# A change to a kernel

A Trainium2 kernel in raw Bass. Each change is traced through the code before it is run; then its result is given, and at the end why.

## The inputs

From the reference program:

~~~python
kernel_name = 'mk_perceiver_d2_seqx_r8_da69f1'
~~~

The reference program's inputs, by name, type and shape:

~~~text
x: float32 [2, 128, 128]
ctx_1024: float32 [2, 2048, 128]
mask_Bx1xSxS2_ff0: float32 [2, 1, 128, 2048]
L0_xattn_wq: float32 [128, 16, 8]
L0_xattn_wk: float32 [128, 16, 8]
L0_xattn_wv: float32 [128, 16, 8]
L0_xattn_wo: float32 [16, 8, 128]
L0_attn_W_dq: float32 [64, 128]
L0_attn_W_uq: float32 [128, 64]
L0_attn_W_dkv: float32 [64, 128]
L0_attn_W_uk: float32 [128, 64]
L0_attn_W_uv: float32 [128, 64]
L0_attn_W_o: float32 [128, 128]
L0_ffn_W: float32 [8, 128, 128]
L0_ffn_b: float32 [8, 128]
L0_ffn_logits: float32 [8]
L0_ffn_u: float32 [8]
L1_xattn_Wq: float32 [128, 128]
L1_xattn_Wk: float32 [128, 128]
L1_xattn_Wv: float32 [128, 128]
L1_xattn_Wo: float32 [128, 128]
L1_xattn_bo: float32 [128]
L1_attn_attn_w: float32 [384, 128]
L1_attn_attn_b: float32 [384]
L1_attn_out_w: float32 [128, 128]
L1_attn_out_b: float32 [128]
L1_ffn_router_weight: float32 [16, 128]
L1_ffn_e_bias: float32 [16]
L1_ffn_gate_w: float32 [16, 64, 128]
L1_ffn_up_w: float32 [16, 64, 128]
L1_ffn_down_w: float32 [16, 128, 64]
L1_ffn_sh_gate_w: float32 [128, 128]
L1_ffn_sh_up_w: float32 [128, 128]
L1_ffn_sh_down_w: float32 [128, 128]
~~~

## The kernel

This version passes the check below. Parts that the changes do not touch are left out, as marked.

~~~python
from contextlib import ExitStack
import numpy as np
import concourse.bass as bass
from concourse import mybir
F32 = mybir.dt.float32
BF16 = mybir.dt.bfloat16
U16 = mybir.dt.uint16
U32 = mybir.dt.uint32
I32 = mybir.dt.int32
ALU = mybir.AluOpType
ACT = mybir.ActivationFunctionType
AX = mybir.AxisListType
P = 128
B = 2
H = 16
HD = P // H
SK = 2048
NP = H // 2
NN = NP * B
KB = SK // P
PARTS = 3
# ... lines 22 to 26 left out
VP = 32
U = 4
E = 16
FB = E * 64 // P
FB1 = FB + 1
GROUPS = 4
SCALE = float(HD) ** -0.5
BIG = 3.0e38
BIGHALF = 2.0e38
EPS = 1e-5
ROUTED_SCALE = 2.5
# ... lines 38 to 53 stand in the diff
def perceiver_kernel(nc, packA, packB, packC, packR, packM, ffnW, ffnb, mask, ctxT, selq_d, rep_d, out):
    with ExitStack() as ctx:
        def sb(name, shape, dt=F32):
            return ctx.enter_context(nc.sbuf_tensor(name, shape, dt))
        sems = {}
        def S(name):
            if name not in sems:
                sems[name] = ctx.enter_context(nc.semaphore(name))
            return sems[name]
        bank = ctx.enter_context(nc.psum_tensor("bank", [P, 8, 512], F32))
        kscr = nc.dram_tensor("k_scratch", (2, B, PARTS, H, HD, SK), BF16, kind="Internal").ap()
        wA = sb("wA", [P, PK_A_W])
        wB = sb("wB", [P, PK_B_W])
        wC = sb("wC", [64, PK_C_W])
# ... lines 68 to 71 left out
        selq = sb("selq", [P, PARTS * NP * P], BF16)
        rep = sb("rep", [E, FB * P])
        ident_b = sb("ident_b", [P, P], BF16)
        two_ident = sb("two_ident", [P, 2, P])
# ... lines 76 to 78 left out
        kpair = [sb(f"kpair{i}", [P, SK], BF16) for i in range(U)]
        vpair = [sb(f"vpair{i}", [P, KB, VP]) for i in range(2)]
        q_f = sb("q_f", [P, B * P])
# ... lines 82 to 98 left out
        y0 = sb("y0", [P, B])
        yt = sb("yt", [P, B])
# ... lines 101 to 110 stand in the diff
        o_flat = sb("o_flat", [P, B, 512])
        s_mx = sb("s_mx", [P, 8, 4])
        s_rec = sb("s_rec", [P, B, H])
        att = sb("att", [P, B, P])
        attT = sb("attT", [P, B * P])
        w_g = sb("w_g", [P, P])
        w_gT = sb("w_gT", [P, P])
        k_effT = sb("k_effT", [64, P])
        v_eff = sb("v_eff", [64, P])
        wk_eff = sb("wk_eff", [P, P])
        wv_eff = sb("wv_eff", [P, P])
        gum = sb("gum", [1, 64])
# ... lines 123 to 125 left out
        flag_f = sb("flag_f", [P, 2])
        flag_i = sb("flag_i", [1, 1], I32)
        ones_col = sb("ones_col", [P, 1])
# ... lines 129 to 149 left out
        def B_(k, w=P):
            return wB[:, PK_B[k]:PK_B[k] + w]
        def C_(k):
            return wC[:, PK_C[k]:PK_C[k] + P]
        def R_(k, w=P):
            return wR[0:1, PK_R[k]:PK_R[k] + w]
        ident = A_("ident")
        ones_row = R_("ones")
        sel_o = B_("sel_o", 18).rearrange("p (a c) -> p a c", a=2)
        WK = [A_("wk0"), B_("wk1")]
        WV = [A_("wv0"), B_("wv1")]
        WQ = [A_("wq0"), B_("wq1")]
        WO = [A_("wo0"), B_("wo1")]
# ... lines 163 to 171 stand in the diff
            sp.dma_start(wA[:, :], packA).then_inc(S("in_A"), 16)
# ... lines 173 to 185 stand in the diff
                                     kparts[:, kp, b * SK:(b + 1) * SK]).then_inc(S(f"k_stored{b}"), 16)
            def load_k(l, p, b, u):
                for a in range(2):
                    row = a * HOFF
                    for kp in range(PARTS):
                        times = K_TIMES[kp]
                        src = kscr[l, b, kp, bass.ds(p * 2 + a, 1), :, :].rearrange("h d t -> (h d) t")
                        src = src.unsqueeze(0).to_broadcast([times, HD, SK])
                        sp.dma_start(kpair[u][row:row + times * HD, :], src).then_inc(S(f"k_loaded{u}"), 16)
                        row += times * HD
            def cross_k(l):
                for b in range(B):
                    sp.wait_ge(S(f"k_stored{b}"), 16 * PARTS * (l + 1))
                for n in range(3):
# ... lines 200 to 205 stand in the diff
                        load_k(l, i * 2 + (u + 3) // 2, (u + 3) % B, (u + 3) % U)
                sp.wait_ge(S("b_done"), 8 * (NN * l + 12))
                load_k(l, NP - 1, 1, 3)
            store_k(0)
            sp.wait_ge(S("k_ones"), U)
            cross_k(0)
            sp.dma_start(wM[:, :], packM).then_inc(S("in_M"), 16)
            sp.dma_start(rep[:, :], rep_d).then_inc(S("in_M"), 16)
            store_k(1)
            sp.wait_ge(S("idx"), 1)
            idx = sp.value_load(gidx[0:1, 0:1], min_val=0, max_val=7)
            sp.dma_start(wsel[:, :], ffnW[bass.ds(idx, 1), :, :]).then_inc(S("in_sel"), 16)
            sp.dma_start(bsel[:, :], ffnb[bass.ds(idx, 1), :]).then_inc(S("in_sel"), 16)
            cross_k(1)
            sp.wait_ge(S("y_ready"), 2)
            sp.dma_start(out.rearrange("b t d -> t b d"), x).then_inc(S("out_done"), 16)
            sp.wait_ge(S("out_done"), 16)
        @block.gpsimd
        def _(pool):
# ... lines 225 to 237 stand in the diff
            def prep_k(l, c):
                pool.wait_ge(S("k_mid"), 8 * l + c + 1)
                cols = slice(c * 512, (c + 1) * 512)
                pool.tensor_tensor(kparts[:, 2, cols], k_rest[c % 2][:, :], kparts[:, 1, cols], ALU.subtract) \
                    .then_inc(S("k_low"), 1)
            def cross_v(l):
                pool.wait_ge(S("v_copied"), 8 * (l + 1))
# ... lines 245 to 250 left out
                with pool.Fori(0, 4) as i:
                    for u in range(U):
                        W = KB * VW
                        src = vl[:, bass.ds(i * (U * W) + u * W, W)].rearrange("p (k w) -> p k w", w=VW)
                        one(i * U + u, src, u)
            def causal(l):
                for w in range(8):
                    pool.wait_ge(S("s_copied"), 8 * l + w + 1)
                    v = s_sb[:, w, :].rearrange("p (h k) -> p h k", h=4)
# ... lines 260 to 271 stand in the diff
            pool.wait_ge(S("v_pair"), NN)
# ... lines 273 to 285 stand in the diff
            norm("n5")
            for f in range(FB):
                pool.wait_ge(S("f_inner"), f + 1)
                pool.wait_ge(S("f_weight"), f // 2 + 1)
                pool.tensor_tensor(f_h[:, f, :], f_h[:, f, :], f_c[:, f, :], ALU.mult).then_inc(S("f_scaled"), 1)
        @block.scalar
        def _(act):
# ... lines 293 to 298 left out
            def copy(dst, src, scale=1.0):
                return act.activation(dst, src, ACT.Copy, scale=scale)
            def prep_k(l, c):
                k = 8 * l + c
                act.wait_ge(S("k_proj"), k + 1)
                if l and c % 4 == 0:
                    act.wait_ge(S(f"k_stored{c // 4}"), 16 * PARTS)
                copy(kparts[:, 0, c * 512:(c + 1) * 512], bank[:, k_bank(l, c), :]).then_inc(S("k_high"), 1)
            def prep_v(l, c):
                act.wait_ge(S("v_proj"), 8 * l + c + 1)
                b, kb = c // 4, (c % 4) * 4
                copy(v_all[l][:, :, b, kb:kb + 4, 0:16].rearrange("p a k w -> p k a w"),
                     bank[:, v_bank(l, c), :].rearrange("p (k a w) -> p k a w", k=4, a=NP)).then_inc(S("v_copied"), 1)
            def norm(ph):
                act.wait_ge(S(f"{ph}_xnTp"), 1)
                copy(xnT[:, :], bank[:, 0, 0:256]).then_inc(S(f"{ph}_xnT"), 1)
            def query(l):
                act.wait_ge(S("q_proj"), l + 1)
                copy(q_f[:, :], bank[:, 1, 0:256], SCALE).then_inc(S("q_f"), 1)
                act.wait_ge(S("q_f"), l + 1)
                copy(q_parts[:, 0, :], q_f[:, :]).then_inc(S("q_high"), 1)
            def cross(l):
# ... lines 321 to 330 left out
                def take_o(n, u):
                    act.wait_ge(S("pv_done"), n * 4 + (C_PV + 4 * g0))
                    copy(o_sb[(u + 1) % 2][:, :], bank[:, 7, 0:256]).then_inc(S("o_taken"), 1)
# ... lines 334 to 360 left out
                with act.Fori(0, 3) as i:
                    for v in range(1, U + 1):
                        body(i * U + v, v, True, True)
                for v in range(1, U):
                    n = 12 + v
                    body(n, v, n + 3 < NN, n + 1 < NN, n - 14 if n >= 14 else None)
# ... lines 367 to 375 stand in the diff
                copy(v32[:, :, :, 0:HD], bank[:, 3, 0:256].rearrange("p (b h d) -> p b h d", b=B, d=HD)) \
# ... lines 377 to 385 stand in the diff
                    copy(pT[:, w, :], bank[:, w % 2, :]).then_inc(S("p_copied1"), 1)
# ... lines 387 to 394 stand in the diff
                        p_copy(w - 5)
# ... lines 396 to 402 stand in the diff
            act.wait_ge(S("in_R"), 16)
            link(act.activation(gum[:, 0:8], R_("u", 8), ACT.Ln))
            act.activation(gum[:, 8:16], gum[:, 0:8], ACT.Ln, scale=-1.0).then_inc(S("gum_ln"), 1)
            act.wait_ge(S("gum_shift"), 1)
# ... lines 407 to 432 stand in the diff
            norm("n5")
            act.wait_ge(S("r_logits"), 1)
# ... lines 435 to 443 left out
            copy(combT[:, :], bank[0:E, 2, 0:256]).then_inc(S("combT"), 1)
# ... lines 445 to 451 left out
        def _(dve):
# ... lines 453 to 463 left out
            V.memset(ones_col[:, :], 1.0).then_inc(S("exp_done"), C_EXP)
            V.memset(r_gs[:, :, :], -BIG).then_inc(S("o_div"), C_DIV)
# ... lines 466 to 472 stand in the diff
                for b in range(B):
# ... lines 474 to 481 stand in the diff
                link(V.tensor_scalar(yt[:, :], yt[:, :], -0.5, 1.5, ALU.mult, ALU.add))
                link(V.tensor_tensor(rstd[:, :], yt[:, :], y0[:, :], ALU.mult))
# ... lines 484 to 489 stand in the diff
                dve.wait_ge(S("k_high"), k + 1)
                if k >= 2:
                    dve.wait_ge(S("k_low"), k - 1)
                V.tensor_tensor(k_rest[c % 2][:, :], bank[:, k_bank(l, c), :], kparts[:, 0, cols], ALU.subtract) \
                    .then_inc(S("k_rest1"), 1)
                dve.wait_ge(S("k_rest1"), k + 1)
                V.tensor_copy(kparts[:, 1, cols], k_rest[c % 2][:, :]).then_inc(S("k_mid"), 1)
            def query(l):
                dve.wait_ge(S("q_high"), l + 1)
                link(V.tensor_tensor(q_rest[:, :], q_f[:, :], q_parts[:, 0, :], ALU.subtract))
                link(V.tensor_copy(q_parts[:, 1, :], q_rest[:, :]))
                V.tensor_tensor(q_parts[:, 2, :], q_rest[:, :], q_parts[:, 1, :], ALU.subtract) \
                    .then_inc(S("q_split"), 1)
            def cross(l):
# ... lines 504 to 509 left out
                def rows(n, u):
# ... lines 511 to 519 left out
                def divide(n, off, b):
                    ps = bank[:, 6, 256:256 + 18].rearrange("p (a c) -> p a c", a=2)
                    dve.wait_ge(S("o_heads"), n + 16 * l)
                    V.reciprocal(o_rec[:, :], ps[:, :, HD]).then_inc(S("o_rec"), 1)
# ... lines 524 to 537 left out
                for n in range(3):
                    for w in range(4):
                        maxima(n, n, w)
                    if n < 2:
                        rows(n, n)
                with dve.Fori(0, 3) as i:
                    for v in range(1, U + 1):
                        body(i * U + v, v, i, True, True)
                for v in range(1, U):
                    n = 12 + v
# ... lines 548 to 555 stand in the diff
                link(last)
# ... lines 557 to 571 stand in the diff
                        .then_inc(S("s_max"), 1)
                def s_sub(w):
                    dve.wait_ge(S("s_max"), 8 * l + w + 1)
                    v = s_sb[:, w, :].rearrange("p (h k) -> p h k", h=4)
                    V.tensor_tensor(v, v, s_mx[:, w, :].unsqueeze(2).to_broadcast([P, 4, P]), ALU.subtract) \
                        .then_inc(S("s_sub"), 1)
                def p_copy(w):
                    dve.wait_ge(S("p_trans"), 8 * l + w + 1)
                    V.tensor_copy(pT[:, w, :], bank[:, w % 2, :]).then_inc(S("p_copied0"), 1)
# ... lines 581 to 589 stand in the diff
                    dve.wait_ge(S("o_back"), 2 * l + b + 1)
                    o = bank[:, 5 + b, :].rearrange("p (h w) -> p h w", w=VP)
                    link(V.reciprocal(s_rec[:, b, :], o[:, :, HD]))
                    V.tensor_tensor(att[:, b, :].rearrange("p (h d) -> p h d", h=H), o[:, :, 0:HD],
                                    s_rec[:, b, :].unsqueeze(2).to_broadcast([P, H, HD]), ALU.mult) \
                        .then_inc(S("att"), 1)
                dve.wait_ge(S("att"), 2 * l + 2)
                if l == 0:
                    link(V.tensor_tensor(x[:, :, :], att[:, :, :], x[:, :, :], ALU.add))
                else:
                    dve.wait_ge(S("att_out"), 1)
                    link(V.tensor_tensor(x[:, :, :], bank[:, 4, 0:256].rearrange("p (b d) -> p b d", b=B), x[:, :, :],
                                         ALU.add))
            dve.wait_ge(S("in_R"), 16)
# ... lines 604 to 646 stand in the diff
            self_attention(1)
            norm("n5")
            dve.wait_ge(S("r_exp"), 1)
            link(V.tensor_scalar(r_e[:, :, :], r_e[:, :, :], 1.0, None, ALU.add))
            link(V.reciprocal(r_sc[:, :, :], r_e[:, :, :]))
            link(V.tensor_tensor(r_scb[:, :, :], r_sc[:, :, :],
                                 bank[:, 1, 64:64 + E].unsqueeze(1).to_broadcast([P, B, E]), ALU.add))
            g4 = r_scb[:, :, :].rearrange("p b (g k) -> p (b g) k", k=4)
            V.tensor_tensor(r_six[:, :, 0:3], g4[:, :, 0:3], g4[:, :, 1:4], ALU.add)
            V.tensor_tensor(r_six[:, :, 3:5], g4[:, :, 0:2], g4[:, :, 2:4], ALU.add)
            link(V.tensor_tensor(r_six[:, :, 5:6], g4[:, :, 0:1], g4[:, :, 3:4], ALU.add))
# ... lines 658 to 683 left out
            V.tensor_tensor(comb[:, :, :], r_mr2[:, :, :], r_sum[:, :].unsqueeze(2).to_broadcast([P, B, E]),
                            ALU.mult).then_inc(S("comb"), 1)
            for f in range(FB1 + 1):
                if f < FB1:
# ... lines 688 to 690 left out
                    V.scalar_tensor_tensor(f_a[:, f % 2, :], f_t[:, f, :], 1.0, bank[:, 3 + f % 4, 0:256],
                                           ALU.add, ALU.mult).then_inc(S("f_silu"), 1)
                if f:
                    dve.wait_ge(S("f_silu"), f)
                    V.scalar_tensor_tensor(f_h[:, f - 1, :], f_a[:, (f - 1) % 2, :], 0.5,
                                           bank[:, 3 + (f - 1) % 4, 256:512], ALU.mult, ALU.mult) \
                        .then_inc(S("f_inner"), 1)
            for b in range(B):
                dve.wait_ge(S("down_done"), 1)
                V.tensor_tensor(x[:, b, :], bank[:, b, 0:P], x[:, b, :], ALU.add).then_inc(S("y_ready"), 1)
        @block.tensor
        def _(pe):
            T = nc.tensor
            def mm(out_, lhsT, rhs, start=True, stop=True, **kw):
                return T.matmul(out_, lhsT=lhsT, rhs=rhs, start=start, stop=stop, **kw)
            def prep_k(l, c):
# ... lines 707 to 719 stand in the diff
                last.then_inc(S("v_proj"), 1)
            def norm(ph):
                for b in range(B):
                    pe.wait_ge(S(f"{ph}_xn"), b + 1)
                    last = T.transpose(bank[:, 0, b * P:(b + 1) * P], xn[:, b, :], ident)
                last.then_inc(S(f"{ph}_xnTp"), 1)
                pe.wait_ge(S(f"{ph}_xnT"), 1)
            def query(l):
                mm(bank[:, 1, 0:256], WQ[l], xnT[:, :]).then_inc(S("q_proj"), 1)
            def cross(l, masked):
                g0 = NN * l
                def put(p_off, b, done, extra=None):
# ... lines 732 to 737 left out
                    last.then_inc(S(done), 1)
# ... lines 739 to 743 left out
                def a_unit(n, u, w):
                    if w == 0:
                        pe.wait_ge(S("qm_put"), n + (g0 + 1))
                        pe.wait_ge(S(f"k_loaded{u % U}"), (n - u % U) * 24 + 96 * (g0 // U + 1))
# ... lines 748 to 825 left out
                for k in range(4):
# ... lines 827 to 835 left out
                    if k < 3:
                        m, w = ahead[2 * k + 1]
# ... lines 838 to 843 stand in the diff
                for v in range(1, U):
                    n = 12 + v
# ... lines 846 to 848 left out
            def cross_out(l):
                pe.wait_ge(S("o_div"), 16 * (l + 1) + C_DIV)
                pe.wait_ge(S("max_done"), 4 * NN * (l + 1))
                if l == 0:
                    pe.wait_ge(S("k_rest1"), 8 + 3)
                for b in range(B):
# ... lines 855 to 888 stand in the diff
                        pe.wait_ge(S(f"p_copied{w % 2}"), 4 * l + w // 2)
                    for h in range(4):
                        last = T.transpose(bank[:, w % 2, h * P:(h + 1) * P], s_sb[:, w, h * P:(h + 1) * P], ident)
                    last.then_inc(S("p_trans"), 1)
                def values(w):
# ... lines 894 to 900 stand in the diff
                    pe.wait_ge(S("o_flat"), 2 * l + b + 1)
                    for g in range(4):
# ... lines 903 to 914 stand in the diff
                        transposes(w - 4)
                        if w >= 5:
# ... lines 917 to 920 left out
                if l:
                    pe.wait_ge(S("att"), 4)
                    for b in range(B):
                        last = T.transpose(bank[:, 3, b * P:(b + 1) * P], att[:, b, :], ident)
                    last.then_inc(S("attT_p"), 1)
                    pe.wait_ge(S("attT"), 1)
                    for b in range(B):
                        mm(bank[:, 4, b * P:(b + 1) * P], attT[:, b * P:(b + 1) * P], B_("aoT"), stop=False)
                        last = mm(bank[:, 4, b * P:(b + 1) * P], ones_row, R_("bout"), start=False)
                    last.then_inc(S("att_out"), 1)
            pe.wait_ge(S("in_A"), 16)
# ... lines 932 to 955 stand in the diff
            pe.wait_ge(S("m_zero"), 2)
            pe.wait_ge(S("v_copied"), 8)
            pe.wait_ge(S("idents"), 1)
            entries = pe.value_load(flag_i[0:1, 0:1], min_val=0, max_val=P * B * SK)
            with pe.If(entries > 0):
                cross(0, True)
# ... lines 962 to 984 stand in the diff
            cross_out(1)
            norm("n4")
            self_attention(1)
            norm("n5")
            for b in range(B):
                mm(bank[:, 1, b * E:(b + 1) * E], xnT[:, b * P:(b + 1) * P], B_("router", E))
            mm(bank[:, 1, 64:64 + E], ones_row, R_("ebias", E)).then_inc(S("r_logits"), 1)
# ... lines 992 to 1032 left out
def constants():
    one = np.uint16(0x3F80)
    selq = np.zeros((P, PARTS, NP, P), np.uint16)
    for h in range(H):
        for s, (_, qp) in enumerate(SLOTS):
            for d in range(HD):
                selq[h * HD + d, qp, h // 2, (h % 2) * HOFF + s * HD + d] = one
    sel_o = np.zeros((P, 2, 9), np.float32)
    for t in range(4):
        for a in range(2):
            for d in range(HD):
# ... lines 1044 to 1060 stand in the diff
                            f["L0_xattn_wv"].reshape(P, P), f["L0_xattn_wo"].reshape(P, P), ident], axis=1)
    aw = f["L1_attn_attn_w"].reshape(H, 3, HD, P)
    ab = f["L1_attn_attn_b"].reshape(H, 3, HD)
    aq, ak, av = (aw[:, i].reshape(P, P).T for i in range(3))
# ... lines 1065 to 1071 stand in the diff
                            f["L1_ffn_e_bias"], np.ones(P, np.float32)])[None, :]
    down = np.concatenate([f["L1_ffn_down_w"].transpose(0, 2, 1).reshape(E * 64, P), f["L1_ffn_sh_down_w"].T], axis=0)
    packM = np.concatenate([f["L1_ffn_gate_w"].reshape(E * 64, P).T, f["L1_ffn_sh_gate_w"].T,
                            f["L1_ffn_up_w"].reshape(E * 64, P).T, f["L1_ffn_sh_up_w"].T,
                            down.reshape(FB1, P, P).transpose(1, 0, 2).reshape(P, FB1 * P)], axis=1)
    ctxT = f["ctx_1024"].reshape(B * SK, P).T
    ins = dict(packA=packA, packB=packB, packC=packC, packR=packR, packM=packM, ffnW=f["L0_ffn_W"], ffnb=f["L0_ffn_b"],
               mask=f["mask_Bx1xSxS2_ff0"], ctxT=ctxT, selq_d=selq, rep_d=rep)
# ... lines 1080 to 1089 left out
~~~

## The check

Each version is built for the chip and then run in the instruction-level simulator with its race detector on. The run must end, and the outputs must be finite and agree with the reference within bounds. A version can fail by a data race, a semaphore race, a deadlock, NaN or inf, wrong values, a read of memory that it has not written, or a refusal by the build. The simulator fills memory that was never written with NaN and refuses most reads of bytes that still belong to an earlier tile.

## Change 1, to the kernel above

~~~diff
--- before.py
+++ after.py
@@ -38,16 +38,16 @@
 PK_A = dict(x=0, wq0=256, wk0=384, wv0=512, wo0=640, ident=768)
 PK_A_W = 896
 PK_B = dict(wk1=0, wv1=128, wq1=256, wo1=384, w_oT=512, w_uv=640, w_uk=704, aq=768, ak=896, av=1024,
-            aoT=1152, router=1280, hsel=1296, sel_o=1300, bq=1318, bk=1319)
-PK_B_W = 1320
+            aoT=1152, router=1280, hsel=1296, qsel=1300, sel_o=1304, bq=1322, bk=1323)
+PK_B_W = 1324
 PK_C = dict(w_dq=0, w_uqT=128, w_dkv=256)
 PK_C_W = 384
 PK_R = dict(u=0, logits=8, bo1=16, bv=144, bout=272, ebias=400, ones=416)
 PK_R_W = 544
 PK_M = dict(gate=0, up=1152, down=2304)
 PK_M_W = 3456
-K1_BANK = (0, 1, 2, 3, 4, 5, 4, 3)
-K1_UNIT = 2
+K1_BANK = (0, 1, 2, 3, 2, 3, 2, 3)
+SUB_POOL = (1, 3, 5)
 C_EXP = 4
 C_PV = 16
 C_DIV = 2
@@ -101,10 +101,9 @@
         rstd = sb("rstd", [P, B])
         xn = sb("xn", [P, B, P])
         xnT = sb("xnT", [P, B * P])
-        qT = sb("qT", [P, B * P])
-        kT = sb("kT", [P, B * P])
         dead_v = v_all[0][:, :, :, :, :].rearrange("p a b k w -> p (a b k w)")
         kexp = dead_v[:, 0:B * 4 * P].rearrange("p (b j k) -> p b j k", b=B, j=4)
+        qexp = dead_v[:, B * 4 * P + B * H * VP:2 * B * 4 * P + B * H * VP].rearrange("p (b g q) -> p b g q", b=B, g=4)
         v32 = dead_v[:, B * 4 * P:B * 4 * P + B * H * VP].rearrange("p (b h w) -> p b h w", b=B, h=H)
         s_sb = sb("s_sb", [P, 2 * 4, 512])
         pT = mask_s[:, :, :].rearrange("p b (w n) -> p (b w) n", n=512)
@@ -163,9 +162,9 @@
         def r_bank(k):
             return 2 if k % 2 else 7
         def k_bank(l, c):
-            return K1_BANK[c] if l else 6 + c % 2
+            return K1_BANK[c] if l else 4 + c % 4
         def v_bank(l, c):
-            return 7 if l else 4 + c % 2
+            return 7 - c % 2 if l else 2 + c % 2
         block = ctx.enter_context(nc.Block())
         @block.sync
         def _(sp):
@@ -173,13 +172,12 @@
             for c in range(4):
                 sp.dma_start(ctxT_s[:, c * 1024:(c + 1) * 1024], ctxT[:, c * 1024:(c + 1) * 1024]) \
                     .then_inc(S(f"in_ctx{c}"), 16)
-            sp.dma_start(selq[:, :].bitcast(U16), selq_d).then_inc(S("in_selq"), 16)
-            sp.dma_start(wB[:, :], packB).then_inc(S("in_B"), 16)
-            sp.dma_start(wC[:, :], packC).then_inc(S("in_C"), 16)
             for b in range(B):
                 sp.dma_start(mask_s[:, b, :], mask[b, 0, :, :]).then_inc(S("in_mask"), 16)
             def store_k(l):
                 for b in range(B):
+                    if l == 0 and b:
+                        sp.dma_start(selq[:, :].bitcast(U16), selq_d).then_inc(S("in_selq"), 16)
                     sp.wait_ge(S("k_low"), 8 * l + 4 * b + 4)
                     for kp in range(PARTS):
                         sp.dma_start(kscr[l, b, kp, :, :, :],
@@ -200,6 +198,9 @@
                     if l:
                         sp.wait_ge(S("b_done"), 8 * (NN * l + n - 3))
                     load_k(l, n // B, n % B, n)
+                    if l == 0 and n == 1:
+                        sp.dma_start(wB[:, :], packB).then_inc(S("in_B"), 16)
+                        sp.dma_start(wC[:, :], packC).then_inc(S("in_C"), 16)
                 with sp.Fori(0, 3) as i:
                     for u in range(U):
                         sp.wait_ge(S("b_done"), i * 32 + (8 * (NN * l + u) + 1))
@@ -225,13 +226,8 @@
             pool.memset(mhalf[:, :], -0.5).then_inc(S("mhalf"), 1)
             for i in range(2):
                 pool.memset(vpair[i][:, :, :], 0.0).then_inc(S("v_zero"), 1)
-            for i in range(U):
+            for i in range(U // 2):
                 pool.memset(kpair[i][:, :], 1.0).then_inc(S("k_ones"), 1)
-            pool.wait_ge(S("in_A"), 16)
-            pool.tensor_copy(ident_b[:, :], ident)
-            for a in range(2):
-                last = pool.tensor_copy(two_ident[:, a, :], ident)
-            last.then_inc(S("idents"), 1)
             def norm(ph):
                 pool.wait_ge(S(f"{ph}_var"), 1)
                 pool.tensor_tensor(y0[:, :], ve[:, :], mhalf[:, :], ALU.pow).then_inc(S(f"{ph}_y0"), 1)
@@ -260,12 +256,20 @@
                     pool.affine_select(out=v, in_=v, compare_op=ALU.is_ge, fill=(-BIG if l == 0 else -10000.0),
                                        base=0, pattern=[[0, 4], [-1, P]], channel_multiplier=1) \
                         .then_inc(S("s_masked"), 1)
-                    if l == 0 and w == K1_UNIT:
-                        prep_k(1, 7)
+                    if w - 1 in SUB_POOL:
+                        pool.wait_ge(S("s_max"), 8 * l + w)
+                        v = s_sb[:, w - 1, :].rearrange("p (h k) -> p h k", h=4)
+                        pool.tensor_tensor(v, v, s_mx[:, w - 1, :].unsqueeze(2).to_broadcast([P, 4, P]),
+                                           ALU.subtract).then_inc(S("s_sub_pool"), 1)
             pool.wait_ge(S("mhalf"), 1)
             norm("n0")
             for c in range(8):
                 prep_k(0, c)
+            pool.wait_ge(S("in_A"), 16)
+            pool.tensor_copy(ident_b[:, :], ident)
+            for a in range(2):
+                last = pool.tensor_copy(two_ident[:, a, :], ident)
+            last.then_inc(S("idents"), 1)
             cross_v(0)
             for c in range(4):
                 prep_k(1, c)
@@ -273,13 +277,14 @@
             pool.memset(v32, 0.0).then_inc(S("v32_zero"), 1)
             pool.wait_ge(S("v32_zero"), 1)
             pool.memset(v32[:, :, :, HD:HD + 1], 1.0).then_inc(S("v32_ones"), 1)
+            norm("n1")
+            causal(0)
+            norm("n2")
             for c in range(4, 6):
                 prep_k(1, c)
-            norm("n1")
-            prep_k(1, 6)
-            causal(0)
-            norm("n2")
             norm("n3")
+            for c in range(6, 8):
+                prep_k(1, c)
             cross_v(1)
             norm("n4")
             causal(1)
@@ -367,9 +372,6 @@
                 take_o(NN, 0)
                 act.wait_ge(S("oT_p"), l + 1)
                 copy(oT[:, :], bank[:, 0, 0:256]).then_inc(S("oT"), 1)
-                if l == 0:
-                    for c in range(4, 7):
-                        prep_k(1, c)
             def self_attention(l):
                 act.wait_ge(S("v_self"), l + 1)
                 act.wait_ge(S("v32_ones"), 1)
@@ -377,9 +379,13 @@
                     .then_inc(S("v32"), 1)
                 def s_copy(w):
                     act.wait_ge(S("s_done"), 8 * l + w + 1)
-                    copy(s_sb[:, w, :], bank[:, 4 + w % 4, :]).then_inc(S("s_copied"), 1)
+                    copy(s_sb[:, w, :], bank[:, 4 + w % 3, :]).then_inc(S("s_copied"), 1)
                 def s_exp(w):
-                    act.wait_ge(S("s_sub"), 8 * l + w + 1)
+                    done = sum(k in SUB_POOL for k in range(w + 1))
+                    if w in SUB_POOL:
+                        act.wait_ge(S("s_sub_pool"), len(SUB_POOL) * l + done)
+                    else:
+                        act.wait_ge(S("s_sub"), (8 - len(SUB_POOL)) * l + w + 1 - done)
                     act.activation(s_sb[:, w, :], s_sb[:, w, :], ACT.Exp).then_inc(S("s_exp"), 1)
                 def p_copy(w):
                     act.wait_ge(S("p_trans"), 8 * l + w + 1)
@@ -387,8 +393,6 @@
                 for w in range(8 + 6):
                     if w < 8:
                         s_copy(w)
-                    if l == 0 and w == K1_UNIT:
-                        prep_k(1, 7)
                     if 3 <= w < 11:
                         s_exp(w - 3)
                     if w >= 6 and w % 2 == 0:
@@ -396,7 +400,7 @@
                     if w in (10, 13):
                         b = w // 13
                         act.wait_ge(S("pv_self"), 8 * l + 4 * b + 4)
-                        copy(o_flat[:, b, :], bank[:, 2 + 2 * b, :]).then_inc(S("o_flat"), 1)
+                        copy(o_flat[:, b, :], bank[:, 2 + b, :]).then_inc(S("o_flat"), 1)
                 if l:
                     act.wait_ge(S("attT_p"), 1)
                     copy(attT[:, :], bank[:, 3, 0:256]).then_inc(S("attT"), 1)
@@ -407,26 +411,33 @@
             act.activation(gum[:, 24:32], gum[:, 16:24], ACT.Exp).then_inc(S("gum_exp"), 1)
             act.wait_ge(S("gum_sum"), 1)
             act.activation(gum[:, 33:34], gum[:, 32:33], ACT.Ln).then_inc(S("gum_lse"), 1)
-            for c in range(2):
+            prep_k(0, 0)
+            norm("n0")
+            for c in range(1, 4):
                 prep_k(0, c)
-            norm("n0")
             query(0)
-            for c in range(2, 8):
+            for c in range(4, 8):
                 prep_k(0, c)
             for c in range(8):
                 prep_v(0, c)
             cross(0)
+            for c in range(2):
+                prep_v(1, c)
             norm("n1")
             self_attention(0)
-            for c in range(3):
+            for c in range(4, 6):
+                prep_k(1, c)
+            for c in range(2, 4):
                 prep_v(1, c)
             norm("n2")
-            for c in range(3, 6):
+            for c in range(6, 8):
+                prep_k(1, c)
+            for c in range(4, 6):
                 prep_v(1, c)
             norm("n3")
+            query(1)
             for c in range(6, 8):
                 prep_v(1, c)
-            query(1)
             cross(1)
             norm("n4")
             self_attention(1)
@@ -466,7 +477,18 @@
             V.memset(r_top[:, :, :], BIG)
             V.memset(r_top4[:, :, :], BIG).then_inc(S("pv_done"), C_PV)
             dve.wait_ge(S("pv_done"), C_PV)
-            def norm(ph, between=()):
+            def fold(step):
+                dve.wait_ge(S(f"fold{step}"), 1)
+                if step == 1:
+                    V.tensor_copy(w_g[:, :], bank[:, 4, 0:P])
+                    V.tensor_copy(w_gT[:, :], bank[:, 4, P:2 * P])
+                    V.tensor_copy(v_eff[:, :], bank[0:64, 4, 2 * P:3 * P]).then_inc(S("fold1_c"), 1)
+                elif step == 2:
+                    V.tensor_copy(wv_eff[:, :], bank[:, 5, 0:P])
+                    V.tensor_copy(k_effT[:, :], bank[0:64, 5, P:2 * P]).then_inc(S("fold2_c"), 1)
+                else:
+                    V.tensor_copy(wk_eff[:, :], bank[:, 4, 0:P]).then_inc(S("fold3_c"), 1)
+            def norm(ph, before=None, after=None):
                 for b in range(B):
                     last = V.bn_stats(st[:, b, :], x[:, b, :])
                 link(last)
@@ -474,8 +496,8 @@
                     last = V.bn_aggr(mv[:, b, :], st[:, b, :])
                 link(last)
                 V.tensor_scalar(ve[:, :], mv[:, :, 1], EPS, None, ALU.add).then_inc(S(f"{ph}_var"), 1)
-                for c in between:
-                    prep_k(1, c)
+                if before:
+                    before()
                 dve.wait_ge(S(f"{ph}_y0"), 1)
                 link(V.tensor_tensor(yt[:, :], y0[:, :], y0[:, :], ALU.mult))
                 link(V.tensor_tensor(yt[:, :], yt[:, :], ve[:, :], ALU.mult))
@@ -484,6 +506,8 @@
                 for b in range(B):
                     V.tensor_scalar(xn[:, b, :], x[:, b, :], mv[:, b, 0:1], rstd[:, b:b + 1],
                                     ALU.subtract, ALU.mult).then_inc(S(f"{ph}_xn"), 1)
+                if after:
+                    after()
             def prep_k(l, c):
                 k = 8 * l + c
                 cols = slice(c * 512, (c + 1) * 512)
@@ -548,8 +572,7 @@
                     body(n, v, 3, n + 2 < NN, n + 1 < NN, n - 14 if n >= 14 else None)
                 divide(NN, 16 * (NP - 1), 1)
                 if l == 0:
-                    for c in range(4, 6):
-                        prep_k(1, c)
+                    fold(1)
                 for b in range(B):
                     dve.wait_ge(S("o_out"), 2 * l + b + 1)
                     last = V.tensor_tensor(x[:, b, :], bank[:, 1 + b, 0:P], x[:, b, :], ALU.add)
@@ -557,15 +580,16 @@
             def self_attention(l):
                 bk, bq = (B_("bk", 1), B_("bq", 1)) if l else (0.0, 0.0)
                 for b in range(B):
+                    dve.wait_ge(S("q_self"), l + 1)
+                    q = bank[:, 1, b * P:(b + 1) * P].unsqueeze(1).to_broadcast([P, 4, P])
+                    V.scalar_tensor_tensor(qexp[:, b, :, :], q, bq,
+                                           B_("qsel", 4).unsqueeze(2).to_broadcast([P, 4, P]), ALU.add, ALU.mult) \
+                        .then_inc(S("qexp"), 1)
                     dve.wait_ge(S("k_self"), l + 1)
-                    V.scalar_tensor_tensor(kexp[:, b, :, :],
-                                           bank[:, 2, b * P:(b + 1) * P].unsqueeze(1).to_broadcast([P, 4, P]), bk,
+                    k = bank[:, 2, b * P:(b + 1) * P].unsqueeze(1).to_broadcast([P, 4, P])
+                    V.scalar_tensor_tensor(kexp[:, b, :, :], k, bk,
                                            B_("hsel", 4).unsqueeze(2).to_broadcast([P, 4, P]), ALU.add, ALU.mult) \
                         .then_inc(S("kexp"), 1)
-                    if b == 0:
-                        dve.wait_ge(S("q_self"), l + 1)
-                        V.tensor_scalar(qT[:, :], bank[:, 1, 0:256], bq, SCALE, ALU.add, ALU.mult) \
-                            .then_inc(S("qT"), 1)
                 def s_max(w):
                     dve.wait_ge(S("s_masked"), 8 * l + w + 1)
                     V.tensor_reduce(s_mx[:, w, :], s_sb[:, w, :].rearrange("p (h k) -> p h k", h=4), AX.X, ALU.max) \
@@ -581,9 +605,8 @@
                 for w in range(8 + 4):
                     if w < 8:
                         s_max(w)
-                        s_sub(w)
-                    if l == 0 and w == K1_UNIT:
-                        prep_k(1, 7)
+                        if w not in SUB_POOL:
+                            s_sub(w)
                     if w >= 4 and w % 2 == 0:
                         p_copy(w - 4)
                 for b in range(B):
@@ -604,43 +627,37 @@
             link(V.tensor_reduce(gum[:, 34:35], R_("logits", 8), AX.X, ALU.max))
             V.tensor_scalar(gum[:, 16:24], R_("logits", 8), gum[:, 34:35], None, ALU.subtract) \
                 .then_inc(S("gum_shift"), 1)
-            dve.wait_ge(S("gum_exp"), 1)
-            V.tensor_reduce(gum[:, 32:33], gum[:, 24:32], AX.X, ALU.add).then_inc(S("gum_sum"), 1)
+            for i in range(U // 2, U):
+                V.memset(kpair[i][:, :], 1.0).then_inc(S("k_ones"), 1)
+            def gum_sum():
+                dve.wait_ge(S("gum_exp"), 1)
+                V.tensor_reduce(gum[:, 32:33], gum[:, 24:32], AX.X, ALU.add).then_inc(S("gum_sum"), 1)
+            dve.wait_ge(S("in_A"), 16)
+            norm("n0", gum_sum)
             dve.wait_ge(S("gum_lse"), 1)
             link(V.tensor_scalar(gum[:, 36:44], gum[:, 16:24], gum[:, 33:34], None, ALU.subtract))
             dve.wait_ge(S("gum_ln"), 1)
             link(V.tensor_tensor(gum[:, 44:52], gum[:, 36:44], gum[:, 8:16], ALU.subtract))
             link(V.max(gum[:, 52:60], gum[:, 44:52]))
             V.max_index(gidx[:, :], gum[:, 52:60], gum[:, 44:52]).then_inc(S("idx"), 1)
-            dve.wait_ge(S("in_A"), 16)
-            norm("n0")
-            for c in range(2):
+            for c in range(4):
                 prep_k(0, c)
             query(0)
-            for c in range(2, 8):
+            for c in range(4, 8):
                 prep_k(0, c)
             dve.wait_ge(S("in_mask"), 32)
             mflat = mask_s[:, :, :].rearrange("p b t -> p (b t)")
             V.tensor_scalar(v_scratch(s_sb), mflat, 0.0, None, ALU.not_equal, ALU.add, accum_out=flag_f[:, 0:1]) \
                 .then_inc(S("flag_rows"), 1)
-            dve.wait_ge(S("fold1"), 1)
-            V.tensor_copy(w_g[:, :], bank[:, 2, 0:P])
-            V.tensor_copy(w_gT[:, :], bank[:, 2, P:2 * P])
-            V.tensor_copy(v_eff[:, :], bank[0:64, 2, 2 * P:3 * P]).then_inc(S("fold1_c"), 1)
-            dve.wait_ge(S("fold2"), 1)
-            V.tensor_copy(wv_eff[:, :], bank[:, 3, 0:P])
-            V.tensor_copy(k_effT[:, :], bank[0:64, 3, P:2 * P]).then_inc(S("fold2_c"), 1)
-            dve.wait_ge(S("fold3"), 1)
-            V.tensor_copy(wk_eff[:, :], bank[:, 2, 0:P]).then_inc(S("fold3_c"), 1)
             dve.wait_ge(S("flag_sum"), 1)
-            V.tensor_copy(flag_i[:, :], bank[0:1, 3, 0:1]).then_inc(S("flag"), 1)
+            V.tensor_copy(flag_i[:, :], bank[0:1, 1, 0:1]).then_inc(S("flag"), 1)
             cross(0)
-            norm("n1", (6,))
+            norm("n1", lambda: fold(2), lambda: fold(3))
             self_attention(0)
-            norm("n2")
+            norm("n2", lambda: prep_k(1, 4), lambda: prep_k(1, 5))
             dve.wait_ge(S("ff_out"), 1)
             link(V.tensor_tensor(x[:, :, :], bank[:, 1, 0:256].rearrange("p (b d) -> p b d", b=B), x[:, :, :], ALU.add))
-            norm("n3")
+            norm("n3", lambda: prep_k(1, 6), lambda: prep_k(1, 7))
             query(1)
             cross(1)
             norm("n4")
@@ -707,13 +724,14 @@
                 k = 8 * l + c
                 if l == 0:
                     pe.wait_ge(S(f"in_ctx{c // 2}"), 16)
-                if c >= 2:
-                    pe.wait_ge(S("k_rest1"), k - 1)
+                free = k - 1 if l else k - 3
+                if free > 0 and c >= (2 if l else 4):
+                    pe.wait_ge(S("k_rest1"), free)
                 mm(bank[:, k_bank(l, c), :], WK[l], ctxT_s[:, c * 512:(c + 1) * 512]).then_inc(S("k_proj"), 1)
             def prep_v(l, c):
                 k = 8 * l + c
-                if l or c >= 2:
-                    pe.wait_ge(S("v_copied"), k if l else k - 1)
+                if c >= 2:
+                    pe.wait_ge(S("v_copied"), k - 1)
                 for i in range(4):
                     last = mm(bank[:, v_bank(l, c), i * P:(i + 1) * P],
                               ctxT_s[:, c * 512 + i * P:c * 512 + (i + 1) * P], WV[l])
@@ -838,6 +856,7 @@
                         a_unit(m, m, w)
                 pe.wait_ge(S("qm_put"), g0 + 4)
                 put_exp(1, p_of(0, 1), 1)
+                pe.wait_ge(S("in_B"), 16)
                 with pe.Fori(0, 3) as i:
                     for v in range(1, U + 1):
                         body(i * U + v, v, i, True, True, True)
@@ -855,34 +874,42 @@
                     last = T.transpose(bank[:, 0, b * P:(b + 1) * P], onorm[:, b, :], ident)
                 last.then_inc(S("oT_p"), 1)
                 if l == 0:
-                    for c in range(4, 6):
-                        prep_k(1, c)
+                    pe.wait_ge(S("in_B"), 16)
+                    pe.wait_ge(S("in_C"), 16)
+                    mm(bank[:, 4, 0:P], C_("w_dq"), C_("w_uqT"))
+                    mm(bank[:, 4, P:2 * P], C_("w_uqT"), C_("w_dq"))
+                    mm(bank[0:64, 4, 2 * P:3 * P], B_("w_uv", 64), B_("w_oT")).then_inc(S("fold1"), 1)
                 pe.wait_ge(S("oT"), l + 1)
                 for b in range(B):
                     last = mm(bank[:, 1 + b, 0:P], oT[:, b * P:(b + 1) * P], WO[l], stop=(l == 0))
                     if l:
                         last = mm(bank[:, 1 + b, 0:P], ones_row, R_("bo1"), start=False)
                     last.then_inc(S("o_out"), 1)
+                if l == 0:
+                    pe.wait_ge(S("fold1_c"), 1)
+                    mm(bank[:, 5, 0:P], C_("w_dkv"), v_eff[:, :])
+                    mm(bank[0:64, 5, P:2 * P], B_("w_uk", 64), w_gT[:, :]).then_inc(S("fold2"), 1)
             def self_attention(l):
                 wq, wk, wv = (B_("aq"), B_("ak"), B_("av")) if l else (w_g[:, :], wk_eff[:, :], wv_eff[:, :])
-                mm(bank[:, 2, 0:256], wk, xnT[:, :]).then_inc(S("k_self"), 1)
                 mm(bank[:, 1, 0:256], wq, xnT[:, :]).then_inc(S("q_self"), 1)
                 if l == 0:
-                    pe.wait_ge(S("k_rest1"), 8 + 7)
+                    pe.wait_ge(S("fold3_c"), 1)
+                mm(bank[:, 2, 0:256], wk, xnT[:, :]).then_inc(S("k_self"), 1)
+                if l == 0:
+                    pe.wait_ge(S("k_rest1"), 8 + 4)
                 for b in range(B):
                     last = mm(bank[:, 3, b * P:(b + 1) * P], xnT[:, b * P:(b + 1) * P], wv, stop=(l == 0))
                     if l:
                         last = mm(bank[:, 3, b * P:(b + 1) * P], ones_row, R_("bv"), start=False)
                 last.then_inc(S("v_self"), 1)
-                pe.wait_ge(S("qT"), l + 1)
                 def scores(w):
                     b, g = w // 4, w % 4
-                    rows = slice(g * 32, (g + 1) * 32)
+                    pe.wait_ge(S("qexp"), 2 * l + b + 1)
                     pe.wait_ge(S("kexp"), 2 * l + b + 1)
-                    if w >= 4:
-                        pe.wait_ge(S("s_copied"), 8 * l + w - 3)
-                    mm(bank[:, 4 + g, :], qT[rows, b * P:(b + 1) * P],
-                       kexp[rows, b, :, :].rearrange("p j k -> p (j k)")).then_inc(S("s_done"), 1)
+                    if w >= 3:
+                        pe.wait_ge(S("s_copied"), 8 * l + w - 2)
+                    mm(bank[:, 4 + w % 3, :], qexp[:, b, g, :],
+                       kexp[:, b, :, :].rearrange("p j k -> p (j k)")).then_inc(S("s_done"), 1)
                 def transposes(w):
                     pe.wait_ge(S("s_exp"), 8 * l + w + 1)
                     if w >= 2:
@@ -894,7 +921,7 @@
                     b, g = w // 4, w % 4
                     pe.wait_ge(S(f"p_copied{w % 2}"), 4 * l + w // 2 + 1)
                     for t in range(4):
-                        last = mm(bank[t * 32:(t + 1) * 32, 2 + 2 * b, g * P:(g + 1) * P], v32[:, b, 4 * g + t, :],
+                        last = mm(bank[t * 32:(t + 1) * 32, 2 + b, g * P:(g + 1) * P], v32[:, b, 4 * g + t, :],
                                   pT[:, w, t * P:(t + 1) * P])
                     last.then_inc(S("pv_self"), 1)
                 def back(b):
@@ -903,12 +930,8 @@
                         last = T.transpose(bank[:, 5 + b, g * P:(g + 1) * P], o_flat[:, b, g * P:(g + 1) * P], ident)
                     last.then_inc(S("o_back"), 1)
                 for w in range(8 + 4):
-                    if w < 2:
-                        for g in range(4):
-                            scores(4 * w + g)
-                    if l == 0 and w == 0:
-                        pe.wait_ge(S("v32"), 1)
-                        prep_k(1, 7)
+                    if w < 8:
+                        scores(w)
                     if w >= 4:
                         if w == 4:
                             pe.wait_ge(S("v32"), l + 1)
@@ -932,24 +955,16 @@
             for c in range(2):
                 prep_k(0, c)
             norm("n0")
+            for c in range(2, 4):
+                prep_k(0, c)
             query(0)
-            for c in range(2, 8):
+            for c in range(4, 8):
                 prep_k(0, c)
             for c in range(8):
                 prep_v(0, c)
-            pe.wait_ge(S("in_B"), 16)
-            pe.wait_ge(S("in_C"), 16)
-            mm(bank[:, 2, 0:P], C_("w_dq"), C_("w_uqT"))
-            mm(bank[:, 2, P:2 * P], C_("w_uqT"), C_("w_dq"))
-            mm(bank[0:64, 2, 2 * P:3 * P], B_("w_uv", 64), B_("w_oT")).then_inc(S("fold1"), 1)
-            pe.wait_ge(S("fold1_c"), 1)
-            mm(bank[:, 3, 0:P], C_("w_dkv"), v_eff[:, :])
-            mm(bank[0:64, 3, P:2 * P], B_("w_uk", 64), w_gT[:, :]).then_inc(S("fold2"), 1)
-            pe.wait_ge(S("fold2_c"), 1)
-            mm(bank[:, 2, 0:P], C_("w_dkv"), k_effT[:, :]).then_inc(S("fold3"), 1)
-            pe.wait_ge(S("fold3_c"), 1)
+            pe.wait_ge(S("q_f"), 1)
             pe.wait_ge(S("flag_rows"), 1)
-            mm(bank[0:1, 3, 0:1], flag_f[:, 0:1], ones_col[:, :]).then_inc(S("flag_sum"), 1)
+            mm(bank[0:1, 1, 0:1], flag_f[:, 0:1], ones_col[:, :]).then_inc(S("flag_sum"), 1)
             pe.wait_ge(S("flag"), 1)
             pe.wait_ge(S("q_split"), 1)
             pe.wait_ge(S("in_selq"), 16)
@@ -962,23 +977,31 @@
             with pe.Else():
                 cross(0, False)
             cross_out(0)
-            prep_k(1, 6)
+            for c in range(2):
+                prep_v(1, c)
+            pe.wait_ge(S("fold2_c"), 1)
+            mm(bank[:, 4, 0:P], C_("w_dkv"), k_effT[:, :]).then_inc(S("fold3"), 1)
             norm("n1")
             self_attention(0)
-            for c in range(3):
-                prep_v(1, c)
+            for c in range(4, 6):
+                prep_k(1, c)
+            prep_v(1, 2)
+            pe.wait_ge(S("att"), 2)
+            prep_v(1, 3)
             norm("n2")
             pe.wait_ge(S("in_sel"), 32)
             for b in range(B):
                 mm(bank[:, 1, b * P:(b + 1) * P], xnT[:, b * P:(b + 1) * P], wsel[:, :], stop=False)
                 last = mm(bank[:, 1, b * P:(b + 1) * P], ones_row, bsel[:, :], start=False)
             last.then_inc(S("ff_out"), 1)
-            for c in range(3, 6):
+            for c in range(6, 8):
+                prep_k(1, c)
+            for c in range(4, 6):
                 prep_v(1, c)
             norm("n3")
+            query(1)
             for c in range(6, 8):
                 prep_v(1, c)
-            query(1)
             pe.wait_ge(S("q_split"), 2)
             pe.wait_ge(S("v_copied"), 16)
             cross(1, False)
@@ -1044,17 +1067,19 @@
                 sel_o[t * 32 + a * HD + d, a, d] = 1.0
             sel_o[t * 32 + 2 * HD, a, HD] = 1.0
     hsel = np.zeros((P, 4), np.float32)
+    qsel = np.zeros((P, 4), np.float32)
     for h in range(H):
         hsel[h * HD:(h + 1) * HD, h % 4] = 1.0
+        qsel[h * HD:(h + 1) * HD, h // 4] = SCALE
     rep = np.zeros((E, FB * P), np.float32)
     for e in range(E):
         rep[e, e * 64:(e + 1) * 64] = 1.0
-    return selq.reshape(P, PARTS * NP * P), sel_o.reshape(P, 18), hsel, rep
+    return selq.reshape(P, PARTS * NP * P), sel_o.reshape(P, 18), hsel, qsel, rep
 def kernel(**inp):
     import concourse.bacc as bacc
     from concourse.bass_utils import run_bass_kernel_spmd
     f = {k: np.ascontiguousarray(v) for k, v in inp.items()}
-    selq, sel_o, hsel, rep = constants()
+    selq, sel_o, hsel, qsel, rep = constants()
     x = f["x"]
     ident = np.eye(P, dtype=np.float32)
     packA = np.concatenate([x[0], x[1], f["L0_xattn_wq"].reshape(P, P), f["L0_xattn_wk"].reshape(P, P),
@@ -1065,7 +1090,7 @@
     bq, bk, bv = (ab[:, i].reshape(P) for i in range(3))
     packB = np.concatenate([f["L1_xattn_Wk"].T, f["L1_xattn_Wv"].T, f["L1_xattn_Wq"].T, f["L1_xattn_Wo"].T,
                             f["L0_attn_W_o"].T, f["L0_attn_W_uv"], f["L0_attn_W_uk"], aq, ak, av,
-                            f["L1_attn_out_w"].T, f["L1_ffn_router_weight"].T, hsel, sel_o,
+                            f["L1_attn_out_w"].T, f["L1_ffn_router_weight"].T, hsel, qsel, sel_o,
                             bq[:, None], bk[:, None]], axis=1)
     packC = np.concatenate([f["L0_attn_W_dq"], f["L0_attn_W_uq"].T, f["L0_attn_W_dkv"]], axis=1)
     packR = np.concatenate([f["L0_ffn_u"], f["L0_ffn_logits"], f["L1_xattn_bo"], bv, f["L1_attn_out_b"],
~~~

### Trace

1. Hunks in order.
 - Constants: `qsel` added to packB (width 1324). `K1_BANK` becomes (0,1,2,3,2,3,2,3). `K1_UNIT` is replaced by `SUB_POOL`.
 - Buffers: qT and kT go; `qexp` is carved from `dead_v`.
 - `k_bank`, `v_bank`: layer 0 K in banks 4-7 and V in 2-3; layer 1 V in 7 and 6.
 - SP: the selq DMA moves into `store_k(0)`; packB and packC move into `cross_k(0)`.
 - Pool: two kpair memsets leave, idents come later, `causal` takes three subtractions, layer-1 `prep_k` 4..7 move.
 - ACT: order of prep_k/prep_v, scores in 3 banks, `s_exp` waits, `o_flat` from bank 2+b.
 - DVE: `fold`, `norm(before, after)`, `qexp`, two kpair memsets, flag from bank 1.
 - PE: `free` waits, folds in `cross_out`, full-height scores, new prep order.
 - Host: qsel built and packed.

2. Packing. hsel 1296..1299, qsel 1300..1303, sel_o 1304..1321, bq 1322, bk 1323, width 1324; the concatenate order is hsel, qsel, sel_o, bq, bk. These agree. For head h, qsel is non-zero at column h // 4 and hsel at h % 4, so the contraction of `qexp[:, b, g, :]` with `kexp[:, b, j]` keeps only h = 4g+j, with SCALE once.

3. qexp bytes. B*4*P = 1024 and B*H*VP = 1024, so kexp is 0..1023, v32 1024..2047, qexp 2048..3071 of `dead_v`. No overlap; DVE writes all of qexp before `scores` waits on `S("qexp")` at 2l+b+1. v_all[0] is last read by Pool's `cross_v(0)`, whose products the finished layer-0 cross consumed.

4. Start-up. `k_ones` gets 2 increments from Pool and 2 from DVE; SP waits for U = 4, the full sum, so no subset meets it. DVE signals `n0_var`, then runs `gum_sum`, which needs gum_exp from ACT; ACT does that before `prep_k(0, 0)`. No loop.

5. Layer-0 K. Is a bank overwritten early? c=4 reuses bank 4 and waits `k_rest1` >= 1; c=7 waits >= 4 for bank 7. Each value covers the subtraction that reads the bank, itself after k_high. V: c=2 waits v_copied >= 1 for bank 2. The flag matmul goes to bank 1 after `q_f` >= 1, ACT's read of that bank. PE waits `flag`, which DVE raises after all eight subtractions, before cross reuses 4-7.

6. in_B. PE now waits it in `cross` before the loop and again in `cross_out`. SP issues it after load n=1, needing only k_stored and k_ones. The interior lines of `cross` ahead of that wait are partly left out.

7. Folds. fold1 goes to bank 4 in `cross_out` after o_div and max_done; DVE copies and raises fold1_c, PE then writes bank 5 (fold2), DVE copies in n1's `before`. PE does prep_v(1,0), (1,1), waits fold2_c, writes bank 4 (fold3); DVE copies in n1's `after`, after xn. PE's `self_attention(0)` waits fold3_c before k_self. Each wait is fed.

8. Self attention banks. scores(3) reuses bank 4 and waits s_copied >= 8l+1; scores(7) in bank 5 waits >= 8l+5, the copy of unit 4 from bank 5. Bank 6 held prep_v(1,1); ACT copies it before its n1 xnT copy, which PE awaits, and the Trainium skill gives ScalarE's queue as strict FIFO. v_self in bank 3 waits k_rest1 >= 12, chunk 3.

9. SUB_POOL. Units 1, 3, 5 are subtracted at Pool's w = 2, 4, 6 after s_max >= 8l+w. ACT for unit 5 waits s_sub_pool >= 3l+3; for unit 7, done = 3, s_sub >= 5l+5. DVE makes five s_sub per layer. The counts agree.

10. Late layer-1 chunks, engine by engine after `self_attention(0)`.
 - PE: prep_k 4, 5; prep_v 2; att; prep_v 3; norm n2; `pe.wait_ge(S("in_sel"), 32)`; the ff matmuls with ff_out; then prep_k 6, 7.
 - DVE: n2 with prep_k 4 and 5; `dve.wait_ge(S("ff_out"), 1)`; n3 with prep_k 6 and 7.
 - Pool: n2; prep_k 4, 5; n3; prep_k 6, 7.
 Within these three: chunk 4 needs k_low >= 11, chunk 5 k_low >= 12, both from Pool's early chunks 0..3; chunk 6 needs 13, from Pool's chunk 4. No loop among PE, ACT, DVE and Pool alone.

11. Who raises in_sel? Is SP able to reach it? The unchanged SP order is `store_k(1)`, `sp.wait_ge(S("idx"), 1)`, the value_load, then the two DMAs `.then_inc(S("in_sel"), 16)`. `store_k(1)` runs `sp.wait_ge(S("k_low"), 8 * l + 4 * b + 4)`: b=0 needs 12, b=1 needs 16. The 16th k_low is Pool's prep_k(1, 7).

12. Following the sixteenth increment. Pool's prep_k(1, 7) waits k_mid >= 16, which DVE raises in n3's `after`. DVE reaches n3 only past ff_out >= 1. PE raises ff_out only past in_sel >= 32. SP issues the in_sel DMAs only past k_low >= 16. Also PE issues chunk 6 itself only after that same in_sel wait, so k_proj stops at 14 and k_low stops at 14. Four waits close a circle: SP on k_low 16, PE on in_sel 32, DVE on ff_out, Pool on n3_var.

13. Could the old code have met the same circle? There, chunk 7 ran on every engine inside `self_attention(0)` (`if l == 0 and w == K1_UNIT`), before n2 and before the in_sel wait, so k_low reached 16 independently of ff. The change removes that. The two in_sel DMAs supply exactly 32, so the threshold admits no other source; the SP lines from `store_k(1)` to `cross_k(1)` are not in any hunk.

14. Weighing. The bank moves and folds of steps 5 to 9 close, so no earlier race is expected. The circle of step 12 does not depend on timing. The forecast is that the run stops at the feed-forward of layer 0 with SP, PE, DVE and Pool waiting on one another.

Verdict before the run: it deadlocks (chance of passing: 3 in 100).

### Result

The version deadlocked.

~~~text
DeadlockException: Deadlock detected!
simulate(): machine quiescent with 58 timeline(s) still parked — deadlock:
  core 0 I-1276: parked on SemWait { wait: SyncWait { sync_type: semaphore, id: 158, ant_name: Some("k_proj"), wait_mode: sem_ge_imm, wait_value: Some(15), wait_reg: None }, receive_overhead_ns: 8 }
  core 0 I-2211: parked on SemWait { wait: SyncWait { sync_type: semaphore, id: 235, ant_name: Some("ff_out"), wait_mode: sem_ge_imm, wait_value: Some(1), wait_reg: None }, receive_overhead_ns: 7 }
[cut]
~~~

## Trying a fix

Step 12 found this circle. In the message, `k_proj` at 15 is ACT waiting for layer-1 chunk 6 and `ff_out` at 1 is DVE before n3. The repair lets SP issue both `in_sel` DMAs before `store_k(1)`, which keeps the new chunk order.

~~~diff
--- before.py
+++ after.py
@@ -213,9 +213,9 @@
             sp.dma_start(wM[:, :], packM).then_inc(S("in_M"), 16)
             sp.dma_start(rep[:, :], rep_d).then_inc(S("in_M"), 16)
-            store_k(1)
             sp.wait_ge(S("idx"), 1)
             idx = sp.value_load(gidx[0:1, 0:1], min_val=0, max_val=7)
             sp.dma_start(wsel[:, :], ffnW[bass.ds(idx, 1), :, :]).then_inc(S("in_sel"), 16)
             sp.dma_start(bsel[:, :], ffnb[bass.ds(idx, 1), :]).then_inc(S("in_sel"), 16)
+            store_k(1)
             cross_k(1)
             sp.wait_ge(S("y_ready"), 2)
~~~

DVE raises `idx` before its layer-0 chunks, so `in_sel` reaches 32 without any layer-1 `k_low`; PE then feeds `ff_out` and chunks 6 and 7, and `store_k(1)` gets 16. Counts and space are unchanged. The new risk is that `wsel` or `bsel`, declared in left-out lines, shares bytes still in use during cross attention, or that a later bank reuse hidden by the deadlock races. Both look unlikely. Chance of passing: 85 in 100.

The patched version passed the check.

The run confirms that the deadlock is gone and that the later bank reuse draws no complaint; the patched version was not run on a chip. The patch cures the fault. It keeps every part of the change and gives up only that the b = 0 stores of `store_k(1)` are issued ahead of the two `in_sel` DMAs. Those DMAs could also stand between its two halves, since b = 0 needs `k_low` 12, which chunks 0 to 3 supply.

## Why change 1 failed

The deciding rule comes from the code: SP waits in program order, so a load issued behind a store also waits for all that the store waits for.

In the passing kernel the same SP order was safe because chunks 6 and 7 were issued before PE's `in_sel` wait: chunk 6 ahead of `norm("n1")`, and chunk 7 on PE under `if l == 0 and w == 0` in `self_attention(0)`.

A chip would likely hang too: the Trainium skill's page on debugging hangs lists unsatisfiable semaphore waits as a cause (not run).

The trace in hindsight. The forecast was right, and by the real cause. Steps 10 to 12 decided it.

Step 13 has two false details. The first is "chunk 7 ran on every engine inside `self_attention(0)`". Pool ran it in `causal(0)`, at w = 2; PE, the scalar engine and the vector engine ran it in `self_attention(0)`. The second is the quoted condition: on PE it was `if l == 0 and w == 0`, not `w == K1_UNIT`. The conclusion stands.

Step 6 rested partly on left-out lines of `cross`. The patched version passed with that code, so steps 5 to 9 hide no fault that the check catches. The trace named no second fault, and the run showed none.

To carry over. When producer work is moved past a wait on one engine, check every queue that waits for that work: if it issues whatever satisfies the first wait behind its own wait for the moved work, the waits form a circle. Here the queue was SP, its wait stood before a store, and the awaited signal came from two loads.
